# A change to a kernel

A Trainium2 kernel in raw Bass. Each change is traced through the code before it is run; then its result is given, and at the end why.

## The inputs

From the reference program:

~~~python
kernel_name = 'mk_dlrm_tower_d1_rec_r8_64a30c'
~~~

The reference program's inputs, by name, type and shape:

~~~text
r_dense_features: float32 [2048, 128]
ids: int32 [2048, 26]
tbl_0: float32 [1000, 128]
tbl_1: float32 [1250, 128]
tbl_2: float32 [1000, 128]
tbl_3: float32 [125000, 128]
tbl_4: float32 [1250, 128]
tbl_5: float32 [12500, 128]
tbl_6: float32 [1000, 128]
tbl_7: float32 [1000, 128]
tbl_8: float32 [12500, 128]
tbl_9: float32 [12500, 128]
tbl_10: float32 [1250, 128]
tbl_11: float32 [1250, 128]
tbl_12: float32 [1000, 128]
tbl_13: float32 [1000, 128]
tbl_14: float32 [12500, 128]
tbl_15: float32 [1250, 128]
tbl_16: float32 [12500, 128]
tbl_17: float32 [12500, 128]
tbl_18: float32 [1000, 128]
tbl_19: float32 [12500, 128]
tbl_20: float32 [1000, 128]
tbl_21: float32 [12500, 128]
tbl_22: float32 [1000, 128]
tbl_23: float32 [1000, 128]
tbl_24: float32 [1000, 128]
tbl_25: float32 [1000, 128]
W_top1: float32 [607, 512]
b_top1: float32 [512]
W_top2: float32 [512, 256]
b_top2: float32 [256]
W_top3: float32 [256, 1]
~~~

## The kernel

This version passes the check below.

~~~python
from contextlib import ExitStack
import numpy as np
import concourse.bass as bass
import concourse.mybir as mybir
ALU = mybir.AluOpType
ACT = mybir.ActivationFunctionType
F32 = mybir.dt.float32
F32R = mybir.dt.float32r
F16 = mybir.dt.float16
I32 = mybir.dt.int32
P = 128
TABLES = 26
FIELDS = TABLES + 1
SLOTS = 32
TILES_PER_BLOCK = 4
BLOCK = TILES_PER_BLOCK * P
QUAD = 4
GROUPS = P // QUAD
BATCH = 4
BATCHES = GROUPS // BATCH
COLS = FIELDS - 1
PAIRS = FIELDS * (FIELDS - 1) // 2
CHUNKS = 3
PC = PAIRS // CHUNKS
assert PC * CHUNKS == PAIRS and PC <= P
SELECTED = [7, 12, 13, 22, 23, 24, 25]
NS = len(SELECTED)
SELECTED_ROWS = 1000
CELLS = 8
CP = SELECTED_ROWS // CELLS
RING = 4
def in_runs(fields, longest):
    out = []
    for f in fields:
        if out and out[-1][-1] == f - 1 and len(out[-1]) < longest:
            out[-1].append(f)
        else:
            out.append([f])
    return out
LOTS = in_runs([t + 1 for t in range(TABLES) if t not in SELECTED], 4)
SELECTED_RUNS = in_runs([t + 1 for t in SELECTED], NS)
NL = len(LOTS)
FIRST, BETWEEN, LAST = (
    {(0, 0): [("t", 0)], (0, 1): [("t", 1)], (0, 2): [("t", 2), ("t", 3)], (0, 3): [("t", 4)],
     (0, 4): [("t", 5), ("t", 6), ("d", 0)], (1, 0): [("p", 0)], (1, 1): [("s", 0)], (1, 3): [("s", 1)],
     (2, 0): [("s", 2)], (2, 2): [("s", 3)], (2, 4): [("s", 4)], (3, 0): [("s", 5)], (3, 2): [("s", 6)]},
    {(0, 0): [("d", 0)], (0, 1): [("p", 0)], (0, 2): [("s", 0)], (0, 4): [("s", 1)],
     (1, 0): [("s", 2)], (1, 1): [("s", 3)], (1, 3): [("r", 0)], (1, 4): [("s", 4)],
     (2, 0): [("r", 1)], (2, 1): [("s", 5)], (2, 3): [("r", 2)], (2, 4): [("r", 3)],
     (3, 0): [("s", 6)], (3, 1): [("r", 4)], (3, 3): [("r", 5)], (3, 4): [("r", 6)]},
    {(1, 4): [("r", 0)], (2, 1): [("r", 1)], (2, 2): [("r", 2)], (2, 4): [("r", 3)],
     (3, 0): [("r", 4)], (3, 1): [("r", 5)], (3, 2): [("r", 6)]},
)
def batches_at(j, n):
    if j == 0:
        return list(range(BATCHES)) if n == 0 else []
    return [m for m in range(BATCHES) if m * NL // BATCHES == n]
def pair_runs():
    runs, at = [], 0
    for f in range(FIELDS - 1):
        g = f + 1
        while g < FIELDS:
            n = min(FIELDS - g, PC - at % PC)
            runs.append((f, g, n, at // PC, at % PC))
            at += n
            g += n
    assert at == PAIRS
    return runs
RUNS = pair_runs()
def dlrm_tower(nc, r_dense_features, ids, tables, W_top1, b_top1, W_top2, b_top2, W_top3, out):
    B = r_dense_features.shape[0]
    N1, N2 = W_top1.shape[1], W_top2.shape[1]
    TILES = B // P
    BLOCKS = TILES // TILES_PER_BLOCK
    C1, C2 = N1 // P, N2 // P
    assert B == BLOCKS * BLOCK and W_top1.shape[0] == 2 * P + PAIRS
    assert all(tables[t].shape[0] == SELECTED_ROWS == CP * CELLS for t in SELECTED)
    ids_v = ids.rearrange("(p t) f -> p t f", p=P)
    x_v = r_dense_features.rearrange("(p t) d -> p (t d)", p=P)
    out_v = out.rearrange("(p t) o -> p (t o)", p=P)
    gram_dram = nc.dram_tensor("gram_dram", [P, COLS * P], F32, kind="Internal").ap()
    gram_by_field = gram_dram.rearrange("(i f) (g s) -> f g i s", i=QUAD, g=COLS)
    with ExitStack() as ctx:
        def sb(name, shape, dt=F32):
            return ctx.enter_context(nc.sbuf_tensor(name, shape, dt))
        def pb(name, shape):
            return ctx.enter_context(nc.psum_tensor(name, shape, F32))
        def sem(name):
            return ctx.enter_context(nc.semaphore(name))
        ids_all = sb("ids_all", [P, TILES, TABLES], I32)
        ids_now = sb("ids_now", [P, TILES_PER_BLOCK, TABLES], I32)
        ids_float = sb("ids_float", [P, NS, TILES])
        diagonal = sb("diagonal", [P, 2, TILES_PER_BLOCK, P], F16)
        ones_half = sb("ones_half", [P, P], F16)
        row_int = sb("row_int", [P, CELLS], I32)
        row_of = sb("row_of", [P, CELLS])
        xT = sb("xT", [P, BLOCKS, BLOCK])
        rows = sb("rows", [P, 2, TABLES - NS, P])
        table_hi = sb("table_hi", [P, NS, CELLS, P], F32R)
        table_lo = sb("table_lo", [P, NS, CELLS, P], F32R)
        spread = sb("spread", [P, 2, BLOCK], F16)
        onehot = sb("onehot", [P, RING, BLOCK], F32R)
        chosen = sb("chosen", [P, 2, NS, BLOCK])
        eT = sb("eT", [P, 2, GROUPS, QUAD, SLOTS])
        gram = sb("gram", [P, COLS, TILES_PER_BLOCK, GROUPS])
        pairs = sb("pairs", [P, CHUNKS, QUAD, P])
        w1d = sb("w1d", [P, N1])
        w1p = sb("w1p", [P, CHUNKS, N1])
        w2 = sb("w2", [P, C1, N2])
        w3 = sb("w3", [P, C2])
        b1 = sb("b1", [P, C1])
        b2 = sb("b2", [P, C2])
        h1T = sb("h1T", [P, C1, BLOCK])
        h2T = sb("h2T", [P, C2, BLOCK])
        y_all = sb("y_all", [P, TILES])
        ident = sb("ident", [P, P])
        ident_half = sb("ident_half", [P, P], F16)
        x_rows = gram[:, :, :, :].rearrange("p g t q -> p (g t q)")[:, 0:TILES * P]
        raw = [h2T[:, :, :].rearrange("p c s -> p (c s)"),
               pairs[:, 0:2, :, :].rearrange("p c i s -> p (c i s)")]
        w1x = h1T[:, 0:2, :]
        turned = [pb(f"turned{i}", [P, 4, P]) for i in range(2)]
        product = [pb(f"product{i}", [P, 512]) for i in range(2)]
        layer_ps = [pb(f"layer_ps{i}", [P, 512]) for i in range(2)]
        spread_ps = pb("spread_ps", [P, TILES_PER_BLOCK, P])
        chosen_ps = pb("chosen_ps", [P, 512])
        ids_in = sem("ids_in")
        x_in = sem("x_in")
        w_in = sem("w_in")
        raw_in = [sem(f"raw_in{i}") for i in range(2)]
        ident_clear = sem("ident_clear")
        ident_ready = sem("ident_ready")
        row_int_ready = sem("row_int_ready")
        row_of_ready = sem("row_of_ready")
        ident_half_ready = sem("ident_half_ready")
        ids_float_ready = sem("ids_float_ready")
        ones_ready = sem("ones_ready")
        diagonals_made = sem("diagonals_made")
        ids_copied = sem("ids_copied")
        table_hi_ready = sem("table_hi_ready")
        table_lo_ready = sem("table_lo_ready")
        landed = [[sem(f"landed{i}_{n}") for n in range(NL)] for i in range(2)]
        lots_turned = sem("lots_turned")
        pads_clear = sem("pads_clear")
        w1d_ready = sem("w1d_ready")
        xT_filled = [sem("xT_filled_dve"), sem("xT_filled_act")]
        spread_ready = sem("spread_ready")
        spread_out = sem("spread_out")
        onehots_made = sem("onehots_made")
        onehots_used = sem("onehots_used")
        chosen_out = sem("chosen_out")
        eT_filled = [sem("eT_filled_dve"), sem("eT_filled_act")]
        eT_rest = sem("eT_rest")
        products_ready = sem("products_ready")
        products_out = [sem("products_out_dve"), sem("products_out_act")]
        gram_stored = sem("gram_stored")
        gram_free = sem("gram_free")
        pairs_in = [sem(f"pairs_in{c}") for c in range(CHUNKS)]
        layer_ready = sem("layer_ready")
        layer_out = [sem("layer_out_dve"), sem("layer_out_act")]
        out_done = sem("out_done")
        pool_passed = sem("pool_passed")
        sp_passed = sem("sp_passed")
        LOTS_PER_BLOCK = NL * TILES_PER_BLOCK
        BATCHES_PER_BLOCK = BATCHES * TILES_PER_BLOCK
        CELLS_PER_BLOCK = NS * CELLS
        LAYERS = C1 + C2 + 1
        DVE_LAYERS, ACT_LAYERS = (LAYERS + 1) // 2, LAYERS // 2
        WEIGHTS = 7
        assert LOTS_PER_BLOCK % 2 == 0
        row_slot = {f: n for n, f in enumerate(f for lot in LOTS for f in lot)}
        def wait(eng, semaphore, b, per_block, more):
            if isinstance(b, int) and per_block * b + more <= 0:
                return
            eng.wait_ge(semaphore, b * per_block + more)
        def lots_of(j, who):
            return [n for n in range(NL) if (NL * j + n) % 2 == who]
        def by_member(samples):
            return samples.rearrange("p (i t q) -> p i t q", i=QUAD, q=GROUPS)
        def all_blocks(eng, steps):
            steps(0, FIRST)
            with eng.Fori(1, BLOCKS - 1) as b:
                steps(b, BETWEEN)
            steps(BLOCKS - 1, LAST)
        block = ctx.enter_context(nc.Block())
        @block.sync
        def _(sp):
            sp.dma_start(ids_all[:, :, :], ids_v).then_inc(ids_in, 16)
            sp.dma_start(x_rows, x_v).then_inc(x_in, 16)
            for k, t in enumerate(SELECTED):
                if k >= 2:
                    sp.wait_ge(table_hi_ready, k - 1)
                    sp.wait_ge(table_lo_ready, k - 1)
                sp.dma_start(raw[k % 2][0:CP, :], tables[t].rearrange("(p c) d -> p (c d)", p=CP))\
                  .then_inc(raw_in[k % 2], 16)
            sp.dma_start(w1x[:, 0, :], W_top1[0:P, :]).then_inc(w_in, 16)
            sp.dma_start(w1x[:, 1, :], W_top1[P + PAIRS:2 * P + PAIRS, :]).then_inc(w_in, 16)
            sp.dma_start(w1p[0:PC, :, :], W_top1[P:P + PAIRS, :].rearrange("(c p) n -> p c n", p=PC))\
              .then_inc(w_in, 16)
            sp.dma_start(w2[:, :, :], W_top2.rearrange("(c p) n -> p c n", p=P)).then_inc(w_in, 16)
            sp.dma_start(w3[:, :], W_top3.rearrange("(c p) o -> p (c o)", p=P),
                         allow_slow_non_contiguous=True).then_inc(w_in, 16)
            sp.dma_start(b1[:, :], b_top1.rearrange("(c p) -> p c", p=P),
                         allow_slow_non_contiguous=True).then_inc(w_in, 16)
            sp.dma_start(b2[:, :], b_top2.rearrange("(c p) -> p c", p=P),
                         allow_slow_non_contiguous=True).then_inc(w_in, 16)
            def steps(b, work):
                if work is not FIRST:
                    wait(sp, layer_ready, b, LAYERS, C1 + 1 - LAYERS)
                    sp.sem_inc(sp_passed, 1)
                for who in range(2):
                    wait(sp, products_out[who], b, BATCHES_PER_BLOCK, BATCHES_PER_BLOCK)
                sp.sem_inc(sp_passed, 1)
                sp.dma_start(gram_dram, gram[:, :, :, :].rearrange("p g t q -> p (g t q)"))\
                  .then_inc(gram_stored, 16)
                wait(sp, gram_stored, b, 16, 16)
                sp.sem_inc(gram_free, 1)
                for f, g, n, c, row in RUNS:
                    sp.dma_start(pairs[row:row + n, c, :, :], gram_by_field[f, g - 1:g - 1 + n, :, :])\
                      .then_inc(pairs_in[c], 16)
            all_blocks(sp, steps)
            sp.wait_ge(layer_out[0], BLOCKS * DVE_LAYERS + 1)
            sp.dma_start(out_v, y_all[:, :]).then_inc(out_done, 16)
            sp.wait_ge(out_done, 16)
        @block.gpsimd
        def _(pool):
            nc.gpsimd.memset(ident[:, :], 0.0).then_inc(ident_clear, 1)
            pool.wait_ge(ident_clear, 1)
            nc.gpsimd.affine_select(out=ident[:, :], in_=ident[:, :], compare_op=ALU.not_equal, fill=1.0,
                                    base=0, pattern=[[-1, P]], channel_multiplier=1).then_inc(ident_ready, 1)
            nc.gpsimd.iota(row_int[:, :], pattern=[[1, CELLS]], base=0, channel_multiplier=CELLS)\
              .then_inc(row_int_ready, 1)
            pool.wait_ge(ids_in, 16)
            def steps(b):
                for j in range(TILES_PER_BLOCK):
                    wait(pool, lots_turned, b, LOTS_PER_BLOCK, BLOCKS + NL * (j - 3))
                    nc.gpsimd.tensor_copy(ids_now[:, j, :], ids_all[:, bass.ds(b * TILES_PER_BLOCK + j, 1), :])\
                      .then_inc(ids_copied, 1)
                    for n, lot in enumerate(LOTS):
                        if n == 0:
                            wait(pool, ids_copied, b, TILES_PER_BLOCK, j + 1)
                        wait(pool, lots_turned, b, LOTS_PER_BLOCK, BLOCKS + NL * (j - 2) + n + 1)
                        pool.sem_inc(pool_passed, 1)
                        for f in lot:
                            nc.gpsimd.indirect_dma_start(
                                out=rows[:, j % 2, row_slot[f], :], out_offset=None, in_=tables[f - 1],
                                in_offset=bass.IndirectOffsetOnAxis(ap=ids_now[:, j, f - 1:f], axis=0),
                            ).then_inc(landed[j % 2][n], 16)
            steps(0)
            with pool.Fori(1, BLOCKS) as b:
                steps(b)
        def copy_lot(eng, copy, who, b, j, n):
            if n == lots_of(j, who)[0]:
                wait(eng, products_ready, b, BATCHES_PER_BLOCK, BATCHES * (j - 1))
            f0, k = LOTS[n][0], len(LOTS[n])
            wait(eng, lots_turned, b, LOTS_PER_BLOCK, BLOCKS + NL * j + n + 1)
            copy(eT[:, j % 2, :, :, f0:f0 + k].rearrange("p q i f -> p i q f"),
                 turned[who][:, 0:k, :].rearrange("p f (i q) -> p i q f", i=QUAD)).then_inc(eT_filled[who], 1)
        def copy_products(eng, copy, who, b, j, batches):
            for m in batches:
                if j == 0 and m == 0:
                    wait(eng, gram_free, b, 1, 0)
                wait(eng, products_ready, b, BATCHES_PER_BLOCK, j * BATCHES + m + 1)
                for i in (2 * who, 2 * who + 1):
                    part = slice(SLOTS * i, SLOTS * (i + 1))
                    src = product[m % 2][part, 0:BATCH * QUAD * COLS]\
                        .rearrange("p (k i g) -> p k i g", k=BATCH, i=QUAD)[:, :, i, :]
                    dst = gram[part, :, j % TILES_PER_BLOCK, m * BATCH:(m + 1) * BATCH].rearrange("p g k -> p k g")
                    last = copy(dst, src)
                last.then_inc(products_out[who], 1)
        def result_of(c):
            if c < C1:
                return by_member(h1T[:, c, :]), b1[:, c:c + 1]
            return h2T[:, c - C1, :].rearrange("p (t i q) -> p i t q", i=QUAD, q=GROUPS), b2[:, c - C1:c - C1 + 1]
        @block.vector
        def _(dve):
            nc.vector.memset(eT[:, :, :, :, FIELDS:SLOTS].rearrange("p t q i f -> p (t q i) f"), 0.0)\
              .then_inc(pads_clear, 1)
            dve.wait_ge(row_int_ready, 1)
            nc.vector.tensor_copy(row_of[:, :], row_int[:, :]).then_inc(row_of_ready, 1)
            dve.wait_ge(ident_ready, 1)
            nc.vector.tensor_copy(ident_half[:, :], ident[:, :]).then_inc(ident_half_ready, 1)
            dve.wait_ge(ids_in, 16)
            for k, t in enumerate(SELECTED):
                nc.vector.tensor_copy(ids_float[:, k, :], ids_all[:, :, t]).then_inc(ids_float_ready, 1)
            dve.wait_ge(row_of_ready, 1)
            for k in range(0, BLOCKS, 2):
                dve.wait_ge(lots_turned, k + 1)
                nc.vector.tensor_copy(xT[:, k, :].rearrange("p (i t q) -> p t i q", i=QUAD, q=GROUPS),
                                      turned[0][:, :, :].rearrange("p t (i q) -> p t i q", i=QUAD))\
                  .then_inc(xT_filled[0], 1)
            for who in range(2):
                dve.wait_ge(xT_filled[who], BLOCKS // 2)
            def make_onehots(b, k, cells):
                for c in cells:
                    if c == 0:
                        wait(dve, spread_out, b, NS, k + 1)
                    wait(dve, onehots_used, b, CELLS_PER_BLOCK, k * CELLS + c + 1 - RING)
                    nc.vector.tensor_scalar(onehot[:, c % RING, :], spread[:, k % 2, :], row_of[:, c:c + 1], None,
                                            ALU.is_equal).then_inc(onehots_made, 1)
            def select(b, k):
                make_onehots(b, k, range(RING, CELLS))
                if k + 1 < NS:
                    make_onehots(b, k + 1, range(RING))
            def take_in(k):
                dve.wait_ge(table_hi_ready, k + 1)
                nc.vector.tensor_tensor(table_lo[0:CP, k, :, :].rearrange("p c d -> p (c d)"), raw[k % 2][0:CP, :],
                                        table_hi[0:CP, k, :, :].rearrange("p c d -> p (c d)").bitcast(F32),
                                        ALU.subtract).then_inc(table_lo_ready, 1)
                select(0, k)
            nc.vector.memset(ones_half[:, :], 1.0).then_inc(ones_ready, 1)
            make_onehots(0, 0, range(RING))
            def fill_rest(b, j):
                wait(dve, products_ready, b, BATCHES_PER_BLOCK, BATCHES * (j - 1))
                if j == 0:
                    wait(dve, chosen_out, b, NS, NS)
                nc.vector.tensor_copy(
                    eT[:, j % 2, :, :, 0].rearrange("p q i -> p i q"),
                    xT[:, bass.ds(b, 1), :].rearrange("p o (i t q) -> p (o t) i q", i=QUAD, q=GROUPS)[:, j, :, :])
                for k, f in enumerate(f for run in SELECTED_RUNS for f in run):
                    last = nc.vector.tensor_copy(
                        eT[:, j % 2, :, :, f].rearrange("p q i -> p i q"),
                        chosen[:, bass.ds(b % 2, 1), k, j * P:(j + 1) * P].rearrange("p o (i q) -> p (o i) q", i=QUAD))
                last.then_inc(eT_rest, 1)
            def steps(b, work):
                for j in range(TILES_PER_BLOCK):
                    for n in range(NL):
                        if n in lots_of(j, 0):
                            copy_lot(dve, nc.vector.tensor_copy, 0, b, j, n)
                        if n == 1 and (work is not FIRST or j > 0):
                            fill_rest(b, j)
                        for kind, c in work.get((j, n), []):
                            if kind == "t":
                                take_in(c)
                            if kind == "p":
                                make_onehots(b + 1, 0, range(RING))
                            if kind == "s":
                                select(b + 1, c)
                            if kind == "r" and c % 2 == 0:
                                result(b - 1, c)
                        if work is not FIRST or j > 0:
                            copy_products(dve, nc.vector.tensor_copy, 0, b, j - 1, batches_at(j, n))
                    if work is FIRST and j == 0:
                        fill_rest(b, j)
                        dve.wait_ge(w_in, 16 * WEIGHTS)
                        nc.vector.tensor_tensor(w1d[:, :], w1x[:, 0, :], w1x[:, 1, :], ALU.add)\
                          .then_inc(w1d_ready, 1)
            def result(b, c, bank=layer_ps[0][:, :]):
                wait(dve, layer_ready, b, LAYERS, c + 2)
                if c < C1 + C2:
                    dst, bias = result_of(c)
                    nc.vector.tensor_scalar(dst, by_member(bank), bias, 0.0, ALU.add, ALU.max)\
                      .then_inc(layer_out[0], 1)
                else:
                    nc.vector.tensor_copy(y_all[:, bass.ds(b * TILES_PER_BLOCK, TILES_PER_BLOCK)],
                                          layer_ps[0][:, 0:TILES_PER_BLOCK]).then_inc(layer_out[0], 1)
            all_blocks(dve, steps)
            copy_products(dve, nc.vector.tensor_copy, 0, BLOCKS - 1, TILES_PER_BLOCK - 1, range(BATCHES))
            for c in range(0, LAYERS, 2):
                result(BLOCKS - 1, c, turned[0][:, :, :].rearrange("p t s -> p (t s)") if c == 2 else layer_ps[0][:, :])
        @block.scalar
        def _(act):
            for k in range(1, BLOCKS, 2):
                act.wait_ge(lots_turned, k + 1)
                nc.scalar.copy(xT[:, k, :].rearrange("p (i t q) -> p t i q", i=QUAD, q=GROUPS),
                               turned[1][:, :, :].rearrange("p t (i q) -> p t i q", i=QUAD))\
                  .then_inc(xT_filled[1], 1)
            def make_diagonal(b, k):
                wait(act, spread_ready, b, NS, k - 1)
                for t in range(TILES_PER_BLOCK):
                    last = nc.scalar.activation(diagonal[:, k % 2, t, :], ident_half[:, :], ACT.Copy,
                                                scale=ids_float[:, k, bass.ds(b * TILES_PER_BLOCK + t, 1)])
                last.then_inc(diagonals_made, 1)
            def copy_spread(b, k):
                wait(act, spread_ready, b, NS, k + 1)
                wait(act, onehots_made, b, CELLS_PER_BLOCK, (k - 1) * CELLS)
                nc.scalar.copy(spread[:, k % 2, :], spread_ps[:, :, :].rearrange("p t s -> p (t s)"))\
                  .then_inc(spread_out, 1)
            def copy_chosen(b, k):
                wait(act, onehots_used, b, CELLS_PER_BLOCK, (k + 1) * CELLS)
                if k == 0:
                    wait(act, eT_rest, b, TILES_PER_BLOCK, -TILES_PER_BLOCK)
                nc.scalar.copy(chosen[:, bass.ds(b % 2, 1), k, :].rearrange("p o s -> p (o s)"),
                               chosen_ps[:, :]).then_inc(chosen_out, 1)
            def select(b, k):
                if k + 1 < NS:
                    copy_spread(b, k + 1)
                if k + 2 < NS:
                    make_diagonal(b, k + 2)
                copy_chosen(b, k)
            def split(k):
                act.wait_ge(raw_in[k % 2], 16 * (k // 2 + 1))
                nc.scalar.copy(table_hi[0:CP, k, :, :].rearrange("p c d -> p (c d)"), raw[k % 2][0:CP, :])\
                  .then_inc(table_hi_ready, 1)
            act.wait_ge(ident_half_ready, 1)
            act.wait_ge(ids_float_ready, NS)
            make_diagonal(0, 0)
            make_diagonal(0, 1)
            copy_spread(0, 0)
            split(0)
            def result(b, c, bank=layer_ps[1][:, :]):
                wait(act, layer_ready, b, LAYERS, c + 2)
                dst, bias = result_of(c)
                nc.scalar.activation(dst, by_member(bank), ACT.Relu, bias=bias)\
                  .then_inc(layer_out[1], 1)
            def steps(b, work):
                for j in range(TILES_PER_BLOCK):
                    for n in range(NL):
                        if n in lots_of(j, 1):
                            copy_lot(act, nc.scalar.copy, 1, b, j, n)
                        for kind, c in work.get((j, n), []):
                            if kind == "t":
                                if c + 1 < NS:
                                    split(c + 1)
                                select(0, c)
                            if kind == "p":
                                copy_spread(b + 1, 0)
                            if kind == "s":
                                select(b + 1, c)
                            if kind == "r" and c % 2 == 1:
                                result(b - 1, c)
                        if work is not FIRST or j > 0:
                            copy_products(act, nc.scalar.copy, 1, b, j - 1, batches_at(j, n))
                        if ("d", 0) in work.get((j, n), []):
                            make_diagonal(b + 1, 0)
                            make_diagonal(b + 1, 1)
                if work is FIRST:
                    act.wait_ge(w_in, 16 * WEIGHTS)
            all_blocks(act, steps)
            copy_products(act, nc.scalar.copy, 1, BLOCKS - 1, TILES_PER_BLOCK - 1, range(BATCHES))
            for c in range(1, LAYERS, 2):
                result(BLOCKS - 1, c, turned[1][:, :, :].rearrange("p t s -> p (t s)") if c == 3 else layer_ps[1][:, :])
        @block.tensor
        def _(pe):
            for who in range(2):
                pe.sem_inc(layer_out[who], 1)
            pe.sem_inc(layer_ready, 1)
            pe.wait_ge(ident_ready, 1)
            pe.wait_ge(x_in, 16)
            for k in range(BLOCKS):
                if k >= 2:
                    pe.wait_ge(xT_filled[k % 2], k // 2)
                for t in range(TILES_PER_BLOCK):
                    T = k * TILES_PER_BLOCK + t
                    last = nc.tensor.transpose(turned[k % 2][:, t, :], x_rows[:, T * P:(T + 1) * P], ident[:, :])
                last.then_inc(lots_turned, 1)
            for who in range(2):
                pe.wait_ge(xT_filled[who], BLOCKS // 2)
            def spread_ids(b, k):
                wait(pe, spread_out, b, NS, k)
                wait(pe, diagonals_made, b, NS, k + 1)
                nc.tensor.matmul(spread_ps[:, :, :].rearrange("p t s -> p (t s)"), ones_half[:, :],
                                 diagonal[:, k % 2, :, :].rearrange("p t s -> p (t s)"),
                                 start=True, stop=True).then_inc(spread_ready, 1)
            def select(b, k):
                if k + 1 < NS:
                    spread_ids(b, k + 1)
                wait(pe, chosen_out, b, NS, k)
                for c in range(CELLS):
                    wait(pe, onehots_made, b, CELLS_PER_BLOCK, k * CELLS + c + 1)
                    for part in (table_hi, table_lo):
                        last = nc.tensor.matmul(chosen_ps[:, :], part[0:CP, k, c, :], onehot[0:CP, c % RING, :],
                                                start=(c == 0 and part is table_hi),
                                                stop=(c == CELLS - 1 and part is table_lo))
                    last.then_inc(onehots_used, 1)
            def transpose_lot(b, j, n):
                lot = LOTS[n]
                wait(pe, landed[j % 2][n], b, 32 * len(lot), 16 * len(lot) * (j // 2 + 1))
                who, before = (NL * j + n) % 2, (NL * j + n) // 2
                wait(pe, eT_filled[who], b, LOTS_PER_BLOCK // 2, before)
                for k, f in enumerate(lot):
                    last = nc.tensor.transpose(turned[who][:, k, :], rows[:, j % 2, row_slot[f], :], ident[:, :])
                last.then_inc(lots_turned, 1)
            def multiply(b, j, batches):
                if 0 in batches:
                    for who in range(2):
                        wait(pe, eT_filled[who], b, LOTS_PER_BLOCK // 2,
                             sum(len(lots_of(t, who)) for t in range(j + 1)))
                    wait(pe, eT_rest, b, TILES_PER_BLOCK, j + 1)
                for m in batches:
                    for who in range(2):
                        wait(pe, products_out[who], b, BATCHES_PER_BLOCK, j * BATCHES + m - 1)
                    for k in range(BATCH):
                        q = m * BATCH + k
                        last = nc.tensor.matmul(product[m % 2][:, k * QUAD * COLS:(k + 1) * QUAD * COLS],
                                                eT[:, j % 2, q, :, :].rearrange("p i f -> p (i f)"),
                                                eT[:, j % 2, q, :, 1:FIELDS], start=True, stop=True)
                    last.then_inc(products_ready, 1)
            def pairs_back(b, k):
                runs = sum(run[3] == k for run in RUNS)
                wait(pe, pairs_in[k], b, 16 * runs, 16 * runs)
            def first_layer_of_last():
                b = BLOCKS - 1
                banks = [layer_ps[0][:, :], layer_ps[1][:, :]] + \
                        [turned[i][:, :, :].rearrange("p t s -> p (t s)") for i in range(2)]
                for c in range(C1):
                    if c < 2:
                        wait(pe, layer_out[c], b, (DVE_LAYERS, ACT_LAYERS)[c], 1)
                    nc.tensor.matmul(banks[c], w1d[:, c * P:(c + 1) * P], xT[:, b, :], start=True, stop=False)
                for k in range(CHUNKS):
                    pairs_back(b, k)
                    for c in range(C1):
                        last = nc.tensor.matmul(banks[c], w1p[0:PC, k, c * P:(c + 1) * P],
                                                pairs[0:PC, k, :, :].rearrange("p i s -> p (i s)"),
                                                start=False, stop=(k == CHUNKS - 1))
                        if k == CHUNKS - 1:
                            last.then_inc(layer_ready, 1)
            def result(b, c):
                done = {0: DVE_LAYERS, 1: ACT_LAYERS}
                if c < C1:
                    wait(pe, layer_out[c % 2], b, done[c % 2], c // 2 + 1)
                    units = slice(c * P, (c + 1) * P)
                    nc.tensor.matmul(layer_ps[c % 2][:, :], w1d[:, units],
                                     xT[:, bass.ds(b, 1), :].rearrange("p o s -> p (o s)"), start=True, stop=False)
                    for k in range(CHUNKS):
                        if c == 0:
                            pairs_back(b, k)
                        last = nc.tensor.matmul(layer_ps[c % 2][:, :], w1p[0:PC, k, units],
                                                pairs[0:PC, k, :, :].rearrange("p i s -> p (i s)"),
                                                start=False, stop=(k == CHUNKS - 1))
                elif c < C1 + C2:
                    for who in range(2):
                        most = C1 // 2 if who != c % 2 else c // 2
                        wait(pe, layer_out[who], b, done[who], most + 1)
                    for k in range(C1):
                        last = nc.tensor.matmul(layer_ps[c % 2][:, :], w2[:, k, (c - C1) * P:(c - C1 + 1) * P],
                                                h1T[:, k, :], start=(k == 0), stop=(k == C1 - 1))
                else:
                    for who in range(2):
                        wait(pe, layer_out[who], b, done[who], (C1 + C2) // 2 + 1)
                    for t in range(TILES_PER_BLOCK):
                        for k in range(C2):
                            last = nc.tensor.matmul(layer_ps[0][:, t:t + 1], h2T[:, k, t * P:(t + 1) * P],
                                                    w3[:, k:k + 1], start=(k == 0), stop=(k == C2 - 1))
                last.then_inc(layer_ready, 1)
            def take_in(k):
                pe.wait_ge(table_hi_ready, k + 1)
                pe.wait_ge(table_lo_ready, k + 1)
                select(0, k)
            pe.wait_ge(ones_ready, 1)
            pe.wait_ge(pads_clear, 1)
            spread_ids(0, 0)
            def steps(b, work):
                for j in range(TILES_PER_BLOCK):
                    for n in range(NL):
                        transpose_lot(b, j, n)
                        for kind, c in work.get((j, n), []):
                            if kind == "t":
                                take_in(c)
                            if kind == "p":
                                spread_ids(b + 1, 0)
                            if kind == "s":
                                select(b + 1, c)
                            if kind == "r":
                                result(b - 1, c)
                        if work is not FIRST or j > 0:
                            multiply(b, j - 1, batches_at(j, n))
                if work is FIRST:
                    pe.wait_ge(w_in, 16 * WEIGHTS)
                    pe.wait_ge(w1d_ready, 1)
            all_blocks(pe, steps)
            multiply(BLOCKS - 1, TILES_PER_BLOCK - 1, range(BATCHES))
            first_layer_of_last()
            for c in range(C1, LAYERS):
                result(BLOCKS - 1, c)
    return nc
def kernel(**inputs):
    import concourse.bacc as bacc
    from concourse.bass_utils import run_bass_kernel_spmd
    names = ["r_dense_features", "ids"] + [f"tbl_{t}" for t in range(TABLES)] + \
            ["W_top1", "b_top1", "W_top2", "b_top2", "W_top3"]
    nc = bacc.Bacc("TRN2", target_bir_lowering=False, num_devices=1)
    arrays, aps = {}, {}
    for name in names:
        a = np.ascontiguousarray(inputs[name])
        arrays[f"in_{name}"] = a
        aps[name] = nc.dram_tensor(f"in_{name}", a.shape, mybir.dt.from_np(a.dtype), kind="ExternalInput").ap()
    out = nc.dram_tensor("out_y", [inputs["ids"].shape[0], 1], F32, kind="ExternalOutput").ap()
    dlrm_tower(nc, aps["r_dense_features"], aps["ids"], [aps[f"tbl_{t}"] for t in range(TABLES)],
               aps["W_top1"], aps["b_top1"], aps["W_top2"], aps["b_top2"], aps["W_top3"], out)
    return run_bass_kernel_spmd(nc, [arrays], core_ids=[0]).results[0]["out_y"]
~~~

## The check

Each version is built for the chip and then run in the instruction-level simulator with its race detector on. The run must end, and the outputs must be finite and agree with the reference within bounds. A version can fail by a data race, a semaphore race, a deadlock, NaN or inf, wrong values, a read of memory that it has not written, or a refusal by the build. The simulator fills memory that was never written with NaN and refuses most reads of bytes that still belong to an earlier tile. The race detector takes semaphore waits and drains, with what follows from them, as order. Queue order serves between TensorE's matmuls and transposes, except in the row-tile case below; on another engine it does not order a compute instruction's write after an earlier compute instruction's read, whatever the distance. It also counts as data races, when nothing orders them, two engines on one PSUM bank and 32-partition quadrant, reads included; two matmuls from different row tiles of one tiling mode into one bank and quadrant; and two Pool instructions in which different Q7 cores both read or both write the same 16 partitions, the cores being counted from each operand's start partition. A wait on an engine's compute instruction covers its earlier compute instructions. Most reads of SBUF or PSUM bytes last written under another tensor's name are refused, padding included.

## Change 1, to the kernel above

~~~diff
--- before.py
+++ after.py
@@ -28,7 +28,10 @@
 SELECTED_ROWS = 1000
 CELLS = 8
 CP = SELECTED_ROWS // CELLS
-RING = 4
+LEAD = 4
+RING = 7
+assert NS * CELLS % RING == 0
+SPLIT = 3
 def in_runs(fields, longest):
     out = []
     for f in fields:
@@ -48,11 +51,11 @@
      (1, 0): [("s", 2)], (1, 1): [("s", 3)], (1, 3): [("r", 0)], (1, 4): [("s", 4)],
      (2, 0): [("r", 1)], (2, 1): [("s", 5)], (2, 3): [("r", 2)], (2, 4): [("r", 3)],
      (3, 0): [("s", 6)], (3, 1): [("r", 4)], (3, 3): [("r", 5)], (3, 4): [("r", 6)]},
-    {(1, 4): [("r", 0)], (2, 1): [("r", 1)], (2, 2): [("r", 2)], (2, 4): [("r", 3)],
-     (3, 0): [("r", 4)], (3, 1): [("r", 5)], (3, 2): [("r", 6)]},
+    {(1, 4): [("r", 0)], (2, 0): [("r", 1)], (2, 1): [("r", 2)], (2, 2): [("r", 3)],
+     (2, 3): [("r", 4)], (2, 4): [("r", 5)], (3, 1): [("r", 6)]},
 )
-def batches_at(j, n):
-    if j == 0:
+def batches_at(work, j, n):
+    if j == 0 or work is LAST and j == SPLIT:
         return list(range(BATCHES)) if n == 0 else []
     return [m for m in range(BATCHES) if m * NL // BATCHES == n]
 def pair_runs():
@@ -78,8 +81,9 @@
     ids_v = ids.rearrange("(p t) f -> p t f", p=P)
     x_v = r_dense_features.rearrange("(p t) d -> p (t d)", p=P)
     out_v = out.rearrange("(p t) o -> p (t o)", p=P)
-    gram_dram = nc.dram_tensor("gram_dram", [P, COLS * P], F32, kind="Internal").ap()
-    gram_by_field = gram_dram.rearrange("(i f) (g s) -> f g i s", i=QUAD, g=COLS)
+    gram_dram = nc.dram_tensor("gram_dram", [P, COLS, TILES_PER_BLOCK, GROUPS], F32,
+                              kind="Internal").ap()
+    gram_by_field = gram_dram.rearrange("(i f) g t q -> f g i (t q)", i=QUAD)
     with ExitStack() as ctx:
         def sb(name, shape, dt=F32):
             return ctx.enter_context(nc.sbuf_tensor(name, shape, dt))
@@ -175,6 +179,9 @@
             eng.wait_ge(semaphore, b * per_block + more)
         def lots_of(j, who):
             return [n for n in range(NL) if (NL * j + n) % 2 == who]
+        WHOLE, HEAD, TAIL = (0, TILES_PER_BLOCK), (0, SPLIT), (SPLIT, TILES_PER_BLOCK)
+        def samples_of(tiles):
+            return (tiles[1] - tiles[0]) * P
         def by_member(samples):
             return samples.rearrange("p (i t q) -> p i t q", i=QUAD, q=GROUPS)
         def all_blocks(eng, steps):
@@ -208,18 +215,25 @@
                 if work is not FIRST:
                     wait(sp, layer_ready, b, LAYERS, C1 + 1 - LAYERS)
                     sp.sem_inc(sp_passed, 1)
+                if work is LAST:
+                    relayout(b, b, HEAD)
+                    relayout(b + 1, b, TAIL)
+                else:
+                    relayout(b, b, WHOLE)
+            def relayout(p, b, tiles):
+                t0, t1 = tiles
                 for who in range(2):
-                    wait(sp, products_out[who], b, BATCHES_PER_BLOCK, BATCHES_PER_BLOCK)
+                    wait(sp, products_out[who], b, BATCHES_PER_BLOCK, BATCHES * t1)
                 sp.sem_inc(sp_passed, 1)
-                sp.dma_start(gram_dram, gram[:, :, :, :].rearrange("p g t q -> p (g t q)"))\
-                  .then_inc(gram_stored, 16)
-                wait(sp, gram_stored, b, 16, 16)
+                sp.dma_start(gram_dram[:, :, t0:t1, :], gram[:, :, t0:t1, :]).then_inc(gram_stored, 16)
+                wait(sp, gram_stored, p, 16, 16)
                 sp.sem_inc(gram_free, 1)
                 for f, g, n, c, row in RUNS:
-                    sp.dma_start(pairs[row:row + n, c, :, :], gram_by_field[f, g - 1:g - 1 + n, :, :])\
+                    sp.dma_start(pairs[row:row + n, c, :, t0 * GROUPS:t1 * GROUPS],
+                                 gram_by_field[f, g - 1:g - 1 + n, :, t0 * GROUPS:t1 * GROUPS])\
                       .then_inc(pairs_in[c], 16)
             all_blocks(sp, steps)
-            sp.wait_ge(layer_out[0], BLOCKS * DVE_LAYERS + 1)
+            sp.wait_ge(layer_out[0], (BLOCKS + 1) * DVE_LAYERS + 1)
             sp.dma_start(out_v, y_all[:, :]).then_inc(out_done, 16)
             sp.wait_ge(out_done, 16)
         @block.gpsimd
@@ -268,10 +282,15 @@
                     dst = gram[part, :, j % TILES_PER_BLOCK, m * BATCH:(m + 1) * BATCH].rearrange("p g k -> p k g")
                     last = copy(dst, src)
                 last.then_inc(products_out[who], 1)
-        def result_of(c):
+        def result_of(c, tiles):
+            n = samples_of(tiles)
             if c < C1:
-                return by_member(h1T[:, c, :]), b1[:, c:c + 1]
-            return h2T[:, c - C1, :].rearrange("p (t i q) -> p i t q", i=QUAD, q=GROUPS), b2[:, c - C1:c - C1 + 1]
+                return by_member(h1T[:, c, 0:n]), b1[:, c:c + 1]
+            return h2T[:, c - C1, 0:n].rearrange("p (t i q) -> p i t q", i=QUAD, q=GROUPS), b2[:, c - C1:c - C1 + 1]
+        def bank_of(c, who, last_run):
+            if last_run and c in (2, 3):
+                return turned[who][:, :, :].rearrange("p t s -> p (t s)")
+            return layer_ps[who][:, :]
         @block.vector
         def _(dve):
             nc.vector.memset(eT[:, :, :, :, FIELDS:SLOTS].rearrange("p t q i f -> p (t q i) f"), 0.0)\
@@ -296,12 +315,12 @@
                     if c == 0:
                         wait(dve, spread_out, b, NS, k + 1)
                     wait(dve, onehots_used, b, CELLS_PER_BLOCK, k * CELLS + c + 1 - RING)
-                    nc.vector.tensor_scalar(onehot[:, c % RING, :], spread[:, k % 2, :], row_of[:, c:c + 1], None,
+                    nc.vector.tensor_scalar(onehot[:, (k * CELLS + c) % RING, :], spread[:, k % 2, :], row_of[:, c:c + 1], None,
                                             ALU.is_equal).then_inc(onehots_made, 1)
             def select(b, k):
-                make_onehots(b, k, range(RING, CELLS))
+                make_onehots(b, k, range(LEAD, CELLS))
                 if k + 1 < NS:
-                    make_onehots(b, k + 1, range(RING))
+                    make_onehots(b, k + 1, range(LEAD))
             def take_in(k):
                 dve.wait_ge(table_hi_ready, k + 1)
                 nc.vector.tensor_tensor(table_lo[0:CP, k, :, :].rearrange("p c d -> p (c d)"), raw[k % 2][0:CP, :],
@@ -309,7 +328,7 @@
                                         ALU.subtract).then_inc(table_lo_ready, 1)
                 select(0, k)
             nc.vector.memset(ones_half[:, :], 1.0).then_inc(ones_ready, 1)
-            make_onehots(0, 0, range(RING))
+            make_onehots(0, 0, range(LEAD))
             def fill_rest(b, j):
                 wait(dve, products_ready, b, BATCHES_PER_BLOCK, BATCHES * (j - 1))
                 if j == 0:
@@ -333,31 +352,34 @@
                             if kind == "t":
                                 take_in(c)
                             if kind == "p":
-                                make_onehots(b + 1, 0, range(RING))
+                                make_onehots(b + 1, 0, range(LEAD))
                             if kind == "s":
                                 select(b + 1, c)
                             if kind == "r" and c % 2 == 0:
-                                result(b - 1, c)
+                                result(b - 1, c, b - 1, WHOLE)
                         if work is not FIRST or j > 0:
-                            copy_products(dve, nc.vector.tensor_copy, 0, b, j - 1, batches_at(j, n))
+                            copy_products(dve, nc.vector.tensor_copy, 0, b, j - 1, batches_at(work, j, n))
                     if work is FIRST and j == 0:
                         fill_rest(b, j)
                         dve.wait_ge(w_in, 16 * WEIGHTS)
                         nc.vector.tensor_tensor(w1d[:, :], w1x[:, 0, :], w1x[:, 1, :], ALU.add)\
                           .then_inc(w1d_ready, 1)
-            def result(b, c, bank=layer_ps[0][:, :]):
-                wait(dve, layer_ready, b, LAYERS, c + 2)
+            def result(p, c, b, tiles):
+                n = samples_of(tiles)
+                wait(dve, layer_ready, p, LAYERS, c + 2)
+                bank = bank_of(c, 0, tiles is TAIL)
                 if c < C1 + C2:
-                    dst, bias = result_of(c)
-                    nc.vector.tensor_scalar(dst, by_member(bank), bias, 0.0, ALU.add, ALU.max)\
+                    dst, bias = result_of(c, tiles)
+                    nc.vector.tensor_scalar(dst, by_member(bank[:, 0:n]), bias, 0.0, ALU.add, ALU.max)\
                       .then_inc(layer_out[0], 1)
                 else:
-                    nc.vector.tensor_copy(y_all[:, bass.ds(b * TILES_PER_BLOCK, TILES_PER_BLOCK)],
-                                          layer_ps[0][:, 0:TILES_PER_BLOCK]).then_inc(layer_out[0], 1)
+                    nc.vector.tensor_copy(y_all[:, bass.ds(b * TILES_PER_BLOCK + tiles[0], n // P)],
+                                          bank[:, 0:n // P]).then_inc(layer_out[0], 1)
             all_blocks(dve, steps)
             copy_products(dve, nc.vector.tensor_copy, 0, BLOCKS - 1, TILES_PER_BLOCK - 1, range(BATCHES))
-            for c in range(0, LAYERS, 2):
-                result(BLOCKS - 1, c, turned[0][:, :, :].rearrange("p t s -> p (t s)") if c == 2 else layer_ps[0][:, :])
+            for p, tiles in ((BLOCKS - 1, HEAD), (BLOCKS, TAIL)):
+                for c in range(0, LAYERS, 2):
+                    result(p, c, BLOCKS - 1, tiles)
         @block.scalar
         def _(act):
             for k in range(1, BLOCKS, 2):
@@ -398,10 +420,11 @@
             make_diagonal(0, 1)
             copy_spread(0, 0)
             split(0)
-            def result(b, c, bank=layer_ps[1][:, :]):
-                wait(act, layer_ready, b, LAYERS, c + 2)
-                dst, bias = result_of(c)
-                nc.scalar.activation(dst, by_member(bank), ACT.Relu, bias=bias)\
+            def result(p, c, b, tiles):
+                wait(act, layer_ready, p, LAYERS, c + 2)
+                dst, bias = result_of(c, tiles)
+                bank = bank_of(c, 1, tiles is TAIL)
+                nc.scalar.activation(dst, by_member(bank[:, 0:samples_of(tiles)]), ACT.Relu, bias=bias)\
                   .then_inc(layer_out[1], 1)
             def steps(b, work):
                 for j in range(TILES_PER_BLOCK):
@@ -418,9 +441,9 @@
                             if kind == "s":
                                 select(b + 1, c)
                             if kind == "r" and c % 2 == 1:
-                                result(b - 1, c)
+                                result(b - 1, c, b - 1, WHOLE)
                         if work is not FIRST or j > 0:
-                            copy_products(act, nc.scalar.copy, 1, b, j - 1, batches_at(j, n))
+                            copy_products(act, nc.scalar.copy, 1, b, j - 1, batches_at(work, j, n))
                         if ("d", 0) in work.get((j, n), []):
                             make_diagonal(b + 1, 0)
                             make_diagonal(b + 1, 1)
@@ -428,8 +451,9 @@
                     act.wait_ge(w_in, 16 * WEIGHTS)
             all_blocks(act, steps)
             copy_products(act, nc.scalar.copy, 1, BLOCKS - 1, TILES_PER_BLOCK - 1, range(BATCHES))
-            for c in range(1, LAYERS, 2):
-                result(BLOCKS - 1, c, turned[1][:, :, :].rearrange("p t s -> p (t s)") if c == 3 else layer_ps[1][:, :])
+            for p, tiles in ((BLOCKS - 1, HEAD), (BLOCKS, TAIL)):
+                for c in range(1, LAYERS, 2):
+                    result(p, c, BLOCKS - 1, tiles)
         @block.tensor
         def _(pe):
             for who in range(2):
@@ -459,7 +483,7 @@
                 for c in range(CELLS):
                     wait(pe, onehots_made, b, CELLS_PER_BLOCK, k * CELLS + c + 1)
                     for part in (table_hi, table_lo):
-                        last = nc.tensor.matmul(chosen_ps[:, :], part[0:CP, k, c, :], onehot[0:CP, c % RING, :],
+                        last = nc.tensor.matmul(chosen_ps[:, :], part[0:CP, k, c, :], onehot[0:CP, (k * CELLS + c) % RING, :],
                                                 start=(c == 0 and part is table_hi),
                                                 stop=(c == CELLS - 1 and part is table_lo))
                     last.then_inc(onehots_used, 1)
@@ -486,49 +510,52 @@
                                                 eT[:, j % 2, q, :, :].rearrange("p i f -> p (i f)"),
                                                 eT[:, j % 2, q, :, 1:FIELDS], start=True, stop=True)
                     last.then_inc(products_ready, 1)
-            def pairs_back(b, k):
+            def pairs_back(p, k):
                 runs = sum(run[3] == k for run in RUNS)
-                wait(pe, pairs_in[k], b, 16 * runs, 16 * runs)
-            def first_layer_of_last():
-                b = BLOCKS - 1
-                banks = [layer_ps[0][:, :], layer_ps[1][:, :]] + \
-                        [turned[i][:, :, :].rearrange("p t s -> p (t s)") for i in range(2)]
+                wait(pe, pairs_in[k], p, 16 * runs, 16 * runs)
+            def dense_of(b, tiles):
+                return xT[:, bass.ds(b, 1), :].rearrange("p o (i s) -> p (o i) s", i=QUAD)[
+                    :, :, tiles[0] * GROUPS:tiles[1] * GROUPS]
+            def pairs_of(k, tiles):
+                return pairs[0:PC, k, :, tiles[0] * GROUPS:tiles[1] * GROUPS]
+            def first_layer_at_once(p, b, tiles):
+                n = samples_of(tiles)
                 for c in range(C1):
                     if c < 2:
-                        wait(pe, layer_out[c], b, (DVE_LAYERS, ACT_LAYERS)[c], 1)
-                    nc.tensor.matmul(banks[c], w1d[:, c * P:(c + 1) * P], xT[:, b, :], start=True, stop=False)
+                        wait(pe, layer_out[c], p, (DVE_LAYERS, ACT_LAYERS)[c], 1)
+                    nc.tensor.matmul(bank_of(c, c % 2, True)[:, 0:n], w1d[:, c * P:(c + 1) * P],
+                                     dense_of(b, tiles), start=True, stop=False)
                 for k in range(CHUNKS):
-                    pairs_back(b, k)
+                    pairs_back(p, k)
                     for c in range(C1):
-                        last = nc.tensor.matmul(banks[c], w1p[0:PC, k, c * P:(c + 1) * P],
-                                                pairs[0:PC, k, :, :].rearrange("p i s -> p (i s)"),
-                                                start=False, stop=(k == CHUNKS - 1))
+                        last = nc.tensor.matmul(bank_of(c, c % 2, True)[:, 0:n], w1p[0:PC, k, c * P:(c + 1) * P],
+                                                pairs_of(k, tiles), start=False, stop=(k == CHUNKS - 1))
                         if k == CHUNKS - 1:
                             last.then_inc(layer_ready, 1)
-            def result(b, c):
+            def result(p, c, b, tiles):
+                n = samples_of(tiles)
                 done = {0: DVE_LAYERS, 1: ACT_LAYERS}
                 if c < C1:
-                    wait(pe, layer_out[c % 2], b, done[c % 2], c // 2 + 1)
+                    wait(pe, layer_out[c % 2], p, done[c % 2], c // 2 + 1)
                     units = slice(c * P, (c + 1) * P)
-                    nc.tensor.matmul(layer_ps[c % 2][:, :], w1d[:, units],
-                                     xT[:, bass.ds(b, 1), :].rearrange("p o s -> p (o s)"), start=True, stop=False)
+                    nc.tensor.matmul(layer_ps[c % 2][:, 0:n], w1d[:, units], dense_of(b, tiles),
+                                     start=True, stop=False)
                     for k in range(CHUNKS):
                         if c == 0:
-                            pairs_back(b, k)
-                        last = nc.tensor.matmul(layer_ps[c % 2][:, :], w1p[0:PC, k, units],
-                                                pairs[0:PC, k, :, :].rearrange("p i s -> p (i s)"),
+                            pairs_back(p, k)
+                        last = nc.tensor.matmul(layer_ps[c % 2][:, 0:n], w1p[0:PC, k, units], pairs_of(k, tiles),
                                                 start=False, stop=(k == CHUNKS - 1))
                 elif c < C1 + C2:
                     for who in range(2):
                         most = C1 // 2 if who != c % 2 else c // 2
-                        wait(pe, layer_out[who], b, done[who], most + 1)
+                        wait(pe, layer_out[who], p, done[who], most + 1)
                     for k in range(C1):
-                        last = nc.tensor.matmul(layer_ps[c % 2][:, :], w2[:, k, (c - C1) * P:(c - C1 + 1) * P],
-                                                h1T[:, k, :], start=(k == 0), stop=(k == C1 - 1))
+                        last = nc.tensor.matmul(layer_ps[c % 2][:, 0:n], w2[:, k, (c - C1) * P:(c - C1 + 1) * P],
+                                                h1T[:, k, 0:n], start=(k == 0), stop=(k == C1 - 1))
                 else:
                     for who in range(2):
-                        wait(pe, layer_out[who], b, done[who], (C1 + C2) // 2 + 1)
-                    for t in range(TILES_PER_BLOCK):
+                        wait(pe, layer_out[who], p, done[who], (C1 + C2) // 2 + 1)
+                    for t in range(n // P):
                         for k in range(C2):
                             last = nc.tensor.matmul(layer_ps[0][:, t:t + 1], h2T[:, k, t * P:(t + 1) * P],
                                                     w3[:, k:k + 1], start=(k == 0), stop=(k == C2 - 1))
@@ -552,17 +579,19 @@
                             if kind == "s":
                                 select(b + 1, c)
                             if kind == "r":
-                                result(b - 1, c)
+                                result(b - 1, c, b - 1, WHOLE)
                         if work is not FIRST or j > 0:
-                            multiply(b, j - 1, batches_at(j, n))
+                            multiply(b, j - 1, batches_at(work, j, n))
                 if work is FIRST:
                     pe.wait_ge(w_in, 16 * WEIGHTS)
                     pe.wait_ge(w1d_ready, 1)
             all_blocks(pe, steps)
             multiply(BLOCKS - 1, TILES_PER_BLOCK - 1, range(BATCHES))
-            first_layer_of_last()
+            for c in range(LAYERS):
+                result(BLOCKS - 1, c, BLOCKS - 1, HEAD)
+            first_layer_at_once(BLOCKS, BLOCKS - 1, TAIL)
             for c in range(C1, LAYERS):
-                result(BLOCKS - 1, c)
+                result(BLOCKS, c, BLOCKS - 1, TAIL)
     return nc
 def kernel(**inputs):
     import concourse.bacc as bacc
~~~

### Trace

1. Inventory, in diff order.
 - `RING` goes 4→7; new `LEAD = 4`, `SPLIT = 3`.
 - `LAST` places r1..r6 earlier. `batches_at(work, j, n)` puts all 8 batches of tile 2 at (3,0) in LAST.
 - `gram_dram` becomes 4-D, and `gram_by_field` is re-derived.
 - New `WHOLE/HEAD/TAIL` and `samples_of`.
 - SP: `relayout(p, b, tiles)` runs twice in LAST, touching gram, gram_dram, pairs, `gram_stored`, `gram_free`, `pairs_in`. The final `layer_out` wait changes.
 - `result_of` and `bank_of` take tiles or a last-run flag.
 - DVE: onehot index, LEAD, `result(p, c, b, tiles)`, two closing passes. ACT: the same two passes.
 - PE: onehot index, `pairs_back(p,k)`, `dense_of`, `pairs_of`, `first_layer_at_once`, closing HEAD and TAIL.

2. Space: onehot grows by 3×2048 = 6144 bytes. The r0..r6 work gives LAYERS = 7, and w1x and raw fit C1=4, C2=2. x_rows limits `TILES` to 26. With 16 tiles the sum is:
 - ids 1664+416+448, diagonal 2048, ones 256, row tensors 64, xT 8192: 13088.
 - rows 19456, tables 57344, spread 2048, onehot 14336: 106272.
 - chosen 28672, eT 32768, gram 13312, pairs 6144: 187168.
 - w1d 2048, w1p 6144, w2 4096, w3/b1/b2 40, h1T 8192, h2T 4096, y 64, idents 768: 212616.
 
 The Trainium skill (SBUF) puts usable space at about 208 KiB. It fits by 376 bytes; rounding three tiny tensors to 32 adds 56. With 24 tiles it would not fit.

3. Onehot ring. Global index is 56b + 8k + c, and 56 % 7 = 0, so `(k * CELLS + c) % RING` continues across blocks. Index 7 (k=0, c=7) reuses slot 0 and waits `onehots_used` ≥ 1. For k=1, c=0 (index 8, slot 1) the wait is ≥ 2. At b=1, index 0 waits ≥ 56−6 = 50, covering old index 49, slot 0. PE reads with the same formula. LEAD keeps the old issue order, so the wait only loosens. Closed.

4. Deadlock at LAST (3,0)? PE transposes lot 15, then multiplies tile 2, needing the tile-2 eT fills and `eT_rest` j=3, set at (2,1). DVE and ACT copy the 8 batches at the same slot. PE batch m waits for m−1 copied batches, which both engines make in step. DVE's later lots need batches of tile 1 only. The r entries keep the same order on all three engines; r4 at (2,3) needs r0..r3, done by (2,2). Closed.

5. Shapes. HEAD n = 384: i=4, t=3, q=32. `pairs_of` gives [PC,4,96] and `dense_of` [P,4,96], against a bank of 384 columns, in (i t q) order. `by_member(bank[:, 0:n])` matches. h2T is stored (t i q) and read in P-wide tiles. TAIL n = 128 gives 4×32. y_all columns are 4b+0..2 and 4b+3. The DMA sides have shape [n,4,96] and [n,4,32]. Legal and consistent.

6. Layer counters, with BLOCKS = 4. HEAD uses p=3: `layer_ready` 21+c+2. TAIL uses p=4: 28+c+2. PE adds 7 per pass, plus the initial 1. `layer_out[0]` gains 4 per pass, and the end wait is 5·4+1 = 21, met after TAIL. TAIL first layers c=0,1 wait `layer_out` 17 and 13, all of HEAD. Banks turned[0..1] for c=2,3 were last read by the eT copies, covered by the `eT_filled` waits in the last `multiply`. h1T and h2T overwrites by DVE and ACT in TAIL follow `layer_ready` increments by later PE matmuls, and matmuls complete in program order per the Trainium skill (TensorE). Closed.

7. gram and gram_dram. HEAD stores t 0..2 after `products_out` ≥ 32b+24; copies then write t=3, disjoint bytes. TAIL stores t=3 after 32b+32. The DRAM bytes at t=3 were read by block b−1's pairs DMAs, which PE consumed before `layer_ready` 7b−2. The `gram_stored` waits are 16b+16 and 16(b+1)+16, one DMA outstanding each. Closed.

8. `pairs_in`. HEAD issues, for each run, a DMA with `.then_inc(pairs_in[c], 16)`. Then `relayout(b + 1, b, TAIL)` follows. Question: does anything make SP wait until the HEAD pairs DMAs have landed before issuing the TAIL ones on the same semaphores? The lines between are `wait(sp, products_out[who], b, ..., BATCHES * t1)`, the gram store and `wait(sp, gram_stored, p, 16, 16)`. The first follows from PE's `multiply(BLOCKS - 1, 3, ...)`, which PE runs before its HEAD result, so it carries nothing about pairs. The second is not a wait on `pairs_in`. In earlier blocks the `layer_ready` wait (C1+1−LAYERS) closed this, because PE had passed `pairs_back`; in LAST it stands once, ahead of HEAD, not between the halves.

9. Following it through: let R be the runs of chunk k. PE in HEAD waits `pairs_in[k]` ≥ 16R·4 with p=3. Before it, blocks 0..2 gave 48R. HEAD gives 16R more, and TAIL another 16R to a total of 80R. TAIL DMAs can be in flight before this wait passes, since SP never waits for PE there. So increments of TAIL runs can fill in for missing HEAD ones. The Trainium skill (DMA) warns of this exactly: completion is not FIFO per issuing engine, and two DMAs in flight on one semaphore can let the wait pass early. The wait at 64R can thus be met by different increments. The later wait at 80R is the full total and is sound.

10. Consequence: PE would read `pairs[0:PC, k, :, 0:96]` behind an ambiguous wait. TAIL writes columns 96..127, disjoint from the HEAD reads, so there is no separate overwrite.

11. Weighing. The unordered increments on `pairs_in` hold by structure on every schedule. The ambiguous semaphore wait is primary. Space is a smaller doubt. A semaphore race is the forecast.

Verdict before the run: it fails with a semaphore race (chance of passing: 7 in 100).

### Result

The version failed with a semaphore race.

~~~text
SemaphoreRace: SP (I-209) increments semaphore 144:pairs_in0 from 320 to 336 and is not ordered after PE (I-5148)'s wait for it >= 320, which can be met by SP (I-175) (incremented it to 256), SP (I-176) (incremented it to 272), SP (I-177) (incremented it to 288), SP (I-178) (incremented it to 304), SP (I-179) (incremented it to 320) and also by SP (I-176) (incremented it to 272), SP (I-177) (incremented it to 288), SP (I-178) (incremented it to 304), SP (I-179) (incremented it to 320) and this update: on hardware the wait may pass after either.
~~~

## Trying a fix

Steps 8 and 9 found this fault: chunk 0 has 5 runs, so 320 is PE's HEAD wait at p=3 and 336 a TAIL increment. Chunks 1 and 2 share the slip. TAIL needs its own semaphores; an SP wait for PE would end the overlap of the halves.

~~~diff
--- before.py
+++ after.py
@@ -161,4 +161,5 @@
         gram_free = sem("gram_free")
         pairs_in = [sem(f"pairs_in{c}") for c in range(CHUNKS)]
+        tail_in = [sem(f"tail_in{c}") for c in range(CHUNKS)]
         layer_ready = sem("layer_ready")
         layer_out = [sem("layer_out_dve"), sem("layer_out_act")]
@@ -232,5 +233,5 @@
                     sp.dma_start(pairs[row:row + n, c, :, t0 * GROUPS:t1 * GROUPS],
                                  gram_by_field[f, g - 1:g - 1 + n, :, t0 * GROUPS:t1 * GROUPS])\
-                      .then_inc(pairs_in[c], 16)
+                      .then_inc((tail_in if tiles is TAIL else pairs_in)[c], 16)
             all_blocks(sp, steps)
             sp.wait_ge(layer_out[0], (BLOCKS + 1) * DVE_LAYERS + 1)
@@ -511,7 +512,7 @@
                                                 eT[:, j % 2, q, :, 1:FIELDS], start=True, stop=True)
                     last.then_inc(products_ready, 1)
-            def pairs_back(p, k):
+            def pairs_back(p, k, landed_pairs=pairs_in):
                 runs = sum(run[3] == k for run in RUNS)
-                wait(pe, pairs_in[k], p, 16 * runs, 16 * runs)
+                wait(pe, landed_pairs[k], p, 16 * runs, 16 * runs)
             def dense_of(b, tiles):
                 return xT[:, bass.ds(b, 1), :].rearrange("p o (i s) -> p (o i) s", i=QUAD)[
@@ -527,5 +528,5 @@
                                      dense_of(b, tiles), start=True, stop=False)
                 for k in range(CHUNKS):
-                    pairs_back(p, k)
+                    pairs_back(0, k, tail_in)
                     for c in range(C1):
                         last = nc.tensor.matmul(bank_of(c, c % 2, True)[:, 0:n], w1p[0:PC, k, c * P:(c + 1) * P],
~~~

HEAD's wait of 320 on pairs_in0 is now the total of that semaphore, and TAIL's wait of 80 on tail_in0 is met only by its own five DMAs. Chunks 1 and 2 follow the same pattern. Three more semaphores are taken. HEAD reads and TAIL writes of pairs touch disjoint columns, as do the two halves of gram_dram. The remaining risk is a fault in the closing passes hidden by this message. Chance of passing: 88 in 100.

The patched version passed the check.

The pass confirms that separate counts for TAIL close the fault; no chip ran it. It is a cure that adds no wait, for three more semaphores. "would end the overlap of the halves" overstates the alternative: an SP wait for HEAD's first `layer_ready` increment, placed before TAIL's pair DMAs, would hold those DMAs, yet they could still overlap HEAD's later layers. That place was not tried.

## Why change 1 failed

The deciding rule: for a wait for at least a count, an increment that the wait did not count is safe when it is ordered after the wait, or after the increments that the wait counted. TAIL's increments of `pairs_in` were ordered neither after PE's HEAD wait nor after HEAD's increments. Before the change, SP's `layer_ready` wait ahead of each relayout but the first proved that PE had used the previous pairs.

The trace in hindsight. The forecast was right, and steps 8 and 9 decided it. Step 10's read behind the ambiguous wait has the same cause, and the patched version lacks it.
False: step 2, "w3/b1/b2 40": 8+16+8 = 32, so "212616" is 212608, "fits by 376 bytes" is about 200 and "adds 56" is 64. Step 4, "`eT_rest` j=3, set at (2,1)": that fill is j = 2, raising the count to 4b + 3.
The message's 320 confirms four blocks, which steps 2 and 6 assumed. The reported runs raised no build refusal, which settles the space doubt.

To carry over. When one DMA relayout is split into two on the same semaphore, check that, before the second half starts incrementing, the issuer waits either for the consumer to pass the first half's wait or for the first half's full count on that semaphore; otherwise give the second half its own semaphore. Here the wait for the intermediate store did not show that.
